# A change to a kernel

A Trainium2 kernel in Tile. Each change is traced through the code before it is run; then its result is given, and at the end why.

## The inputs

From the reference program:

~~~python
kernel_name = 'mk_gnn_resnorm_d1_gnn_r8_d3ed68'
~~~

The reference program's inputs, by name, type and shape:

~~~text
x: float32 [12500, 256]
src: int32 [212500]
dst: int32 [212500]
L0_gnn_W_gc: float32 [256, 256]
L0_gnn_b_gc: float32 [256]
L0_gnn_W_res: float32 [256, 256]
L0_gnn_b_res: float32 [256]
L0_gnn_Wg: float32 [256, 64]
L0_gnn_bg: float32 [64]
L0_gnn_w1: float32 [64, 256, 512]
L0_gnn_b1: float32 [64, 512]
L0_gnn_w2: float32 [64, 512, 256]
L0_gnn_b2: float32 [64, 256]
L0_gnn_gamma: float32 [256]
L0_gnn_beta: float32 [256]
~~~

## The kernel

This version passes the check below.

~~~python
from contextlib import ExitStack
import concourse.bass as bass
import concourse.tile as tile
from concourse import mybir
from concourse._compat import with_exitstack
F32 = mybir.dt.float32
F16 = mybir.dt.float16
BF16 = mybir.dt.bfloat16
I32 = mybir.dt.int32
U32 = mybir.dt.uint32
AF = mybir.ActivationFunctionType
ALU = mybir.AluOpType
AX = mybir.AxisListType
PSUM = bass.MemoryType.PSUM
DRAM = bass.MemoryType.DRAM
P = 128
N = 12500
D = 256
H = 512
E = 64
CAP = 1024
EPS = 1e-5
M = 212500
NT = (N + P - 1) // P
NP = NT * P
RAG = N - (NT - 1) * P
C0 = M // P
RE = M - C0 * P
G = 20
MT = (M + P - 1) // P
GR = 8
NG = (MT + GR - 1) // GR
NC = NG * GR
W = P
SL = 64
NOWHERE = 2 * NP
def center(g):
    return (241 * g) >> 2
def first_node(g):
    return max(center(g) - SL, 0)
def last_node(g):
    return min(center(g) + SL, NP - W)
BLOCKS = [8, 8, 7] + [6] * 5 + [5] * 11 + [4] * 11 + [3] * 21 + [2] * 13
RPE = CAP // P
NSLOT = E * RPE
WROW = 2 * H + 4 * D + 4
OUTSIDE = 1000000.0
GROUPS = [(t, 7) for t in range(0, 91, 7)] + [(91, 6)]
D1 = D + 1
DL = D + E
@with_exitstack
def gnn_moe_kernel(
    ctx: ExitStack,
    tc: tile.TileContext,
    x: bass.AP,
    src: bass.AP,
    dst: bass.AP,
    w_gc: bass.AP,
    w_res: bass.AP,
    b_gc: bass.AP,
    b_res: bass.AP,
    wg: bass.AP,
    bg: bass.AP,
    wpack: bass.AP,
    b2: bass.AP,
    gamma: bass.AP,
    beta: bass.AP,
    out: bass.AP,
):
    nc = tc.nc
    V, S, T, GP = nc.vector, nc.scalar, nc.tensor, nc.gpsimd
    DVE, SP = mybir.EngineType.DVE, mybir.EngineType.SP
    dram = ctx.enter_context(tc.tile_pool(name="dram", bufs=1, space=DRAM))
    const = ctx.enter_context(tc.tile_pool(name="const", bufs=1))
    h_d = dram.tile([N, D], F32, name="h_d")
    x2_d = dram.tile([N, D], F32, name="x2_d")
    z_d = dram.tile([2 * NP, D], F32, name="z_d")
    def rows(t):
        return P if t < NT - 1 else RAG
    def whole(ap):
        return ap[: (NT - 1) * P].rearrange("(t p) d -> p t d", p=P)
    diff = const.tile([P, P], I32)
    GP.iota(diff, pattern=[[1, P]], base=0, channel_multiplier=-1)
    ident = const.tile([P, P], F32)
    V.tensor_scalar(ident, diff, 0.0, None, op0=ALU.is_equal)
    before = const.tile([P, P], BF16)
    V.tensor_scalar(before, diff, 0.0, None, op0=ALU.is_gt)
    below = const.tile([P, E], F32)
    V.tensor_scalar(below, diff[:, :E], 0.0, None, op0=ALU.is_lt)
    ones_b = const.tile([P, P], BF16)
    V.memset(ones_b, 1.0)
    ones_f = const.tile([P, P], F32)
    V.memset(ones_f, 1.0)
    lane_b = const.tile([P, P], BF16)
    GP.iota(
        lane_b, pattern=[[1, P]], base=0, channel_multiplier=0,
        allow_small_or_imprecise_dtypes=True,
    )
    lane = const.tile([P, P], F32)
    V.tensor_copy(lane, lane_b)
    slots = const.tile([P, NSLOT], F16)
    GP.iota(
        slots, pattern=[[1, NSLOT]], base=0, channel_multiplier=0,
        allow_small_or_imprecise_dtypes=True,
    )
    part_i = const.tile([P, 1], I32)
    GP.iota(part_i, pattern=[[1, 1]], base=0, channel_multiplier=1)
    part = const.tile([P, 1], F32)
    V.tensor_copy(part, part_i)
    r_out = const.tile([P, NT], F32)
    r_in = const.tile([P, NT], F32)
    acc = const.tile([P, 2 * NP], F32)
    acc2 = acc.rearrange("p (h n) -> p h n", h=2)
    deg_in = const.tile([P, NT + 1], F32)
    V.memset(deg_in, 0.0)
    def rsqrt(pool, o, d, tag=""):
        shape = [d.shape[0], d.shape[1]]
        r = pool.tile(shape, F32, name="rsq_r" + tag)
        S.activation(r, d, AF.Sqrt)
        V.reciprocal(r, r)
        q = pool.tile(shape, F32, name="rsq_q" + tag)
        V.tensor_mul(q, r, r)
        V.tensor_mul(q, q, d)
        V.tensor_scalar(q, q, -0.5, 1.5, op0=ALU.mult, op1=ALU.add)
        V.tensor_mul(o, r, q)
    def hot(o, v2, n, g):
        p = v2.shape[0]
        V.tensor_tensor(
            o.rearrange("p k (a b) -> p k a b", b=2),
            lane_b[:p, None, :n]
            .rearrange("p k (a b) -> p k a b", b=2)
            .to_broadcast([p, g, n // 2, 2]),
            v2[:, :, None, :].to_broadcast([p, g, n // 2, 2]),
            op=ALU.is_equal,
        )
    route = ctx.enter_context(tc.tile_pool(name="route", bufs=1))
    top = route.tile([P, NT, 8], F32)
    V.memset(top, 0.0)
    rk = route.tile([P, NT, 2], F32)
    V.memset(rk, 0.0)
    total = route.tile([P, E], F32)
    V.memset(total, 0.0)
    place = route.tile([P, 2, NSLOT], I32)
    xs = acc.rearrange("p (t d) -> p t d", d=D)
    with ExitStack() as stack:
        one = stack.enter_context(tc.tile_pool(name="d_one", bufs=1))
        hp = stack.enter_context(tc.tile_pool(name="d_hot", bufs=3))
        ps1 = stack.enter_context(tc.tile_pool(name="d_ps1", bufs=1, space=PSUM))
        src_t = one.tile([P, C0 + 1], I32)
        V.memset(src_t[:, C0:], 2 * NP)
        nc.sync.dma_start(
            src_t[:, :C0], src[: C0 * P].rearrange("(p c) -> p c", c=C0)
        )
        nc.sync.dma_start(src_t[:RE, C0:], src[C0 * P :].rearrange("(p c) -> p c", c=1))
        for t0, n in GROUPS:
            nc.sync.dma_start(xs[:, t0 : t0 + n], whole(x)[:, t0 : t0 + n])
        nc.sync.dma_start(xs[:RAG, NT - 1], x[(NT - 1) * P :])
        dig = one.tile([P, 2, C0 + 1], I32)
        dig2 = one.tile([P, 2, C0 + 1, 2], BF16)
        V.tensor_single_scalar(dig[:, 0], src_t, 7, op=ALU.arith_shift_right)
        V.tensor_single_scalar(dig[:, 1], src_t, 127, op=ALU.bitwise_and)
        for k in range(2):
            V.tensor_copy(dig2[:, k], dig[:, k, :, None].to_broadcast([P, C0 + 1, 2]))
        deg = ps1.tile([P, NT], F32)
        for c in range(0, C0 + 1, G):
            g = min(G, C0 + 1 - c)
            o_hi = hp.tile([P, G, NT], BF16, name="o_hi")
            hot(o_hi[:, :g], dig2[:, 0, c : c + g], NT, g)
            o_lo = hp.tile([P, G, P], BF16, name="o_lo")
            hot(o_lo[:, :g], dig2[:, 1, c : c + g], P, g)
            for k in range(g):
                T.matmul(
                    deg, o_lo[:, k], o_hi[:, k], start=c + k == 0, stop=c + k == C0,
                )
        d_out = one.tile([P, NT], F32)
        V.tensor_scalar_max(d_out, deg, 1.0)
        rsqrt(one, r_out, d_out)
    edge_stack = ctx.enter_context(ExitStack())
    edge = edge_stack.enter_context(tc.tile_pool(name="edge", bufs=1))
    wcat = edge.tile([P, 4, DL], F32)
    bias = edge.tile([P, DL], F32)
    src_col = edge.tile([P, NC], I32)
    rel = edge.tile([P, NC], F32)
    low = edge.tile([P, NG], F32)
    til = edge.tile([P, NG, 2], F32)
    n0_row = edge.tile([1, 2, NG], I32)
    with ExitStack() as stack:
        one = stack.enter_context(tc.tile_pool(name="e_one", bufs=1))
        col = stack.enter_context(tc.tile_pool(name="e_col", bufs=2))
        two = stack.enter_context(tc.tile_pool(name="e_two", bufs=2))
        ps1 = stack.enter_context(tc.tile_pool(name="e_ps1", bufs=1, space=PSUM))
        ps2 = stack.enter_context(tc.tile_pool(name="e_ps2", bufs=2, space=PSUM))
        dst_f = one.tile([P, NC], F32)
        last = NC // P - 1
        for k, given in enumerate((src, dst)):
            rows_i = col.tile([P, NC // P, P], I32, name="whole_i")
            V.memset(rows_i[:, last], (0, NOWHERE)[k])
            S.dma_start(
                rows_i[:, :last],
                given[: last * P * P].rearrange("(k p c) -> p k c", p=P, c=P),
            )
            S.dma_start(
                rows_i[: C0 - last * P, last],
                given[last * P * P : C0 * P].rearrange("(p c) -> p c", c=P),
            )
            S.dma_start(
                rows_i[C0 - last * P : C0 - last * P + 1, last, :RE],
                given[C0 * P :].rearrange("(p c) -> p c", p=1),
            )
            rows_f = col.tile([P, NC // P, P], F32, name="whole_f")
            S.copy(rows_f, rows_i)
            for c in range(0, NC // P, 4):
                n = min(4, NC // P - c)
                p = ps2.tile([P, 4, P], F32, name="col_p")
                for i in range(n):
                    T.transpose(p[:, i], rows_f[:, c + i], ident)
                v = p[:, :n].rearrange("p k c -> p (k c)")
                if k == 0:
                    S.copy(src_col[:, c * P : (c + n) * P], v)
                else:
                    S.copy(dst_f[:, c * P : (c + n) * P], v)
        for t0, n in GROUPS + [(NT - 1, 1)]:
            r = rows(t0)
            xt = xs[:r, t0 : t0 + n]
            V.tensor_mul(xt, xt, r_out[:r, t0 : t0 + n, None].to_broadcast([r, n, D]))
            if r == P:
                nc.sync.dma_start(whole(h_d)[:, t0 : t0 + n], xt)
            else:
                nc.sync.dma_start(h_d[t0 * P :], xt[:, 0])
        for t in range(0, 2 * NT, 14):
            GP.memset(acc[:, t * P : (t + 14) * P], 0.0)
        cen = one.tile([1, NG], I32)
        GP.iota(cen, pattern=[[241, NG]], base=0, channel_multiplier=0)
        V.tensor_single_scalar(cen, cen, 2, op=ALU.arith_shift_right)
        lim = one.tile([1, 2, NG], F32)
        V.tensor_scalar(lim[:, 0], cen, float(-SL), 0.0, op0=ALU.add, op1=ALU.max)
        V.tensor_scalar(lim[:, 1], cen, float(SL), float(NP - W), op0=ALU.add, op1=ALU.min)
        n0 = one.tile([1, 2, NG], F32)
        V.tensor_max(n0[:, 0], dst_f[0:1].rearrange("p (g r) -> p g r", r=GR)[:, :, 0], lim[:, 0])
        V.tensor_tensor(n0[:, 0], n0[:, 0], lim[:, 1], op=ALU.min)
        V.tensor_copy(n0_row[:, 0], n0[:, 0])
        V.tensor_single_scalar(n0_row[:, 1], n0_row[:, 0], 7, op=ALU.arith_shift_right)
        V.tensor_copy(n0[:, 1], n0_row[:, 1])
        n0_p = ps1.tile([P, 2, NG], F32)
        T.matmul(
            n0_p.rearrange("p a g -> p (a g)"), ones_f[0:1], n0.rearrange("p a g -> p (a g)"),
            start=True, stop=True,
        )
        n0_b = one.tile([P, 2, NG], F32)
        V.tensor_copy(n0_b, n0_p)
        def by_group(v):
            return v.rearrange("p (g r) -> p g r", r=GR)
        V.tensor_sub(by_group(rel), by_group(dst_f), n0_b[:, 0, :, None].to_broadcast([P, NG, GR]))
        bad = one.tile([P, 2], F32)
        junk = col.tile([P, NC], F32, name="whole_f")
        V.tensor_scalar(
            junk, rel, 0.0, None, op0=ALU.is_lt, op1=ALU.add, accum_out=bad[:, 0:1]
        )
        V.tensor_scalar(
            junk, rel, float(W), None, op0=ALU.is_ge, op1=ALU.add, accum_out=bad[:, 1:2]
        )
        bad_p = ps1.tile([1, 2], F32)
        T.matmul(bad_p, ones_f[:, 0:1], bad, start=True, stop=True)
        bad_f = one.tile([1, 1], F32)
        V.tensor_reduce(bad_f, bad_p, axis=AX.X, op=ALU.add)
        bad_n = one.tile([1, 1], I32)
        V.tensor_scalar_add(bad_n, bad_f, float(M - NC * P))
        dig = one.tile([P, 2, NG], I32)
        V.tensor_scalar_add(dig[:, 0], n0_b[:, 0], part)
        V.tensor_single_scalar(dig[:, 1], dig[:, 0], 127, op=ALU.bitwise_and)
        V.tensor_copy(low, dig[:, 1])
        V.tensor_single_scalar(dig[:, 1], dig[:, 0], 7, op=ALU.arith_shift_right)
        V.tensor_sub(til[:, :, 1], dig[:, 1], n0_b[:, 1])
        V.tensor_scalar(til[:, :, 0], til[:, :, 1], -1.0, 1.0, op0=ALU.mult, op1=ALU.add)
        wg_sb = one.tile([P, 2, E], F32)
        nc.sync.dma_start(wg_sb, wg.rearrange("(c p) o -> p c o", p=P))
        b_col = one.tile([P, 2, 2], F32)
        for k, (w, b) in enumerate(((w_gc, b_gc), (w_res, b_res))):
            nc.sync.dma_start(wcat[:, 2 * k : 2 * k + 2, :D], w.rearrange("(c p) o -> p c o", p=P))
            nc.sync.dma_start(b_col[:, k], b.rearrange("(c p) -> p c", p=P))
        b_bc = one.tile([P, 2, D], F32)
        nc.sync.dma_start(b_bc[:, 0], b_gc[None, :].to_broadcast([P, D]))
        nc.sync.dma_start(b_bc[:, 1], b_res[None, :].to_broadcast([P, D]))
        bg_bc = one.tile([P, E], F32)
        nc.sync.dma_start(bg_bc, bg[None, :].to_broadcast([P, E]))
        for i in range(4):
            wt_p = ps2.tile([P, 4, P], F32, name="col_p")
            for c in range(2):
                T.transpose(wt_p[:, c], wcat[:, i, c * P : (c + 1) * P], ident)
            wT = one.tile([P, 2, P], F32, name="wT")
            V.tensor_copy(wT, wt_p[:, :2])
            wl_p = ps2.tile([P, E], F32, name="wl_p")
            for c in range(2):
                T.matmul(wl_p, wT[:, c], wg_sb[:, c], start=c == 0, stop=c == 1)
            V.tensor_copy(wcat[:, i, D:], wl_p)
        V.tensor_add(bias[:, :D], b_bc[:, 0], b_bc[:, 1])
        bT = one.tile([P, 2, P], F32)
        V.tensor_add(b_col[:, 0], b_col[:, 0], b_col[:, 1])
        V.tensor_copy(bT, b_col[:, 0, :, None].to_broadcast([P, 2, P]))
        bl_p = ps2.tile([P, E], F32, name="wl_p")
        for c in range(2):
            T.matmul(bl_p, bT[:, c], wg_sb[:, c], start=c == 0, stop=c == 1)
        V.tensor_add(bias[:, D:], bl_p, bg_bc)
        unfit = nc.values_load(bad_n[0:1, 0:1])
        with tc.If(unfit > 0):
            with tc.For_i(0, NC, 1) as c:
                s_c = two.tile([P, 1], I32, name="s_c")
                V.tensor_copy(s_c, src_col[:, bass.ds(c, 1)])
                d_c = two.tile([P, 1], F32, name="d_c")
                V.tensor_copy(d_c, dst_f[:, bass.ds(c, 1)])
                r_c = two.tile([P, D], F32, name="r_c")
                GP.indirect_dma_start(
                    out=r_c,
                    out_offset=None,
                    in_=h_d,
                    in_offset=bass.IndirectOffsetOnAxis(ap=s_c[:, :1], axis=0),
                )
                with tc.For_i(0, NT, 1) as t:
                    o_c = two.tile([P, P], F32, name="o_c")
                    V.tensor_scalar(o_c, lane, d_c, None, op0=ALU.is_equal)
                    V.tensor_scalar_add(d_c, d_c, float(-P))
                    p_c = ps2.tile([P, 4, P], F32, name="col_p")
                    for h in range(2):
                        T.matmul(
                            p_c[:, h], r_c[:, h * P : (h + 1) * P], o_c, start=True, stop=True
                        )
                    T.matmul(p_c[:, 2, 0:1], o_c, ones_f[:, 0:1], start=True, stop=True)
                    m = acc2[:, :, bass.ds(t * P, P)]
                    V.tensor_add(m, p_c[:, 0:2], m)
                    m = deg_in[:, bass.ds(t, 1)]
                    V.tensor_add(m, p_c[:, 2, 0:1], m)
            V.memset(rel, -1.0)
    with ExitStack() as stack:
        ps2 = stack.enter_context(tc.tile_pool(name="s_ps2", bufs=2, space=PSUM))
        ps1 = stack.enter_context(tc.tile_pool(name="s_ps1", bufs=1, space=PSUM))
        inner = stack.enter_context(ExitStack())
        one = inner.enter_context(tc.tile_pool(name="s_one", bufs=1))
        hp = inner.enter_context(tc.tile_pool(name="s_hot", bufs=2))
        two = inner.enter_context(tc.tile_pool(name="s_two", bufs=2))
        ring = []
        for i in range(16):
            r = one.tile([P, D1], F32, name=f"ring{i}")
            V.memset(r[:, D:], 1.0)
            ring.append(r)
        zero = one.tile([P, 2 * D], F32)
        V.memset(zero, 0.0)
        z_all = z_d.rearrange("(a p r) d -> a p (r d)", p=P, r=2)
        for a in range(NT):
            nc.sync.dma_start(z_all[a], zero)
        tab = [ps1.tile([P, NSLOT], F32, name=f"tab{k}") for k in range(2)]
        def hots(o, v):
            n = v.shape[1]
            V.tensor_tensor(
                o[:, :n],
                lane[:, None, :].to_broadcast([P, n, P]),
                v[:, :, None].to_broadcast([P, n, P]),
                op=ALU.is_equal,
            )
        shifts = []
        def sums(g, n0, t0):
            if g % 8 == 0:
                shifts.append(hp.tile([P, 8, P], F32, name="shift"))
                hots(shifts[-1], low[:, g : min(g + 8, NG)])
            o = hp.tile([P, GR, W], F32, name="o")
            hots(o, rel[:, g * GR : (g + 1) * GR])
            p = ps2.tile([P, D1], F32, name="p")
            for j in range(GR):
                c = g * GR + j
                r = ring[c % len(ring)]
                GP.indirect_dma_start(
                    out=r[:, :D],
                    out_offset=None,
                    in_=h_d,
                    in_offset=bass.IndirectOffsetOnAxis(ap=src_col[:, c : c + 1], axis=0),
                )
                T.matmul(p, o[:, j], r, start=j == 0, stop=j == GR - 1)
            s = two.tile([P, D], F32, name="s")
            S.copy(s, p[:, :D])
            e = two.tile([P, 2], F32, name="e")
            V.tensor_scalar(e, til[:, g], p[:, D:], None, op0=ALU.mult)
            q = ps2.tile([P, 2 * P + 2], F32, name="q")
            for h in range(2):
                T.transpose(q[:, h * P : (h + 1) * P], s[:, h * P : (h + 1) * P], ident)
            T.matmul(q[:, 2 * P :], shifts[-1][:, g % 8], e, start=True, stop=True)
            m = acc2[:, :, bass.ds(n0, W)]
            V.tensor_add(m, q[:, : 2 * P].rearrange("p (h n) -> p h n", h=2), m)
            m = deg_in[:, bass.ds(t0, 2)]
            V.tensor_add(m, q[:, 2 * P :], m)
        def node(t):
            r = rows(t)
            y = acc2[:r, :, t * P : t * P + P]
            d_in = two.tile([P, 1], F32, name="d_in")
            V.tensor_scalar_max(d_in, deg_in[:, t : t + 1], 1.0)
            rsqrt(two, r_in[:, t : t + 1], d_in)
            root = two.tile([P, 1], F32, name="root")
            V.tensor_mul(root, d_in, r_in[:, t : t + 1])
            xt = two.tile([P, D], F32, name="xt", bufs=3)
            S.dma_start(xt[:r], x[t * P : t * P + r])
            S.activation(xt[:r], xt[:r], AF.Copy, scale=root[:r])
            tp = ps1.tile([P, 3, P], F32, name="tp")
            for k in range(2):
                T.transpose(tp[:, k, :r], xt[:r, k * P : (k + 1) * P], ident[:r, :r])
            xT = two.tile([P, 2, P], F32, name="xT")
            S.copy(xT[:, :, :r], tp[:, :2, :r])
            gp = ps1.tile([P, DL], F32, name="gp")
            for k in range(2):
                T.matmul(
                    gp[:r], acc2[:, k, t * P : t * P + r], wcat[:, k], start=k == 0, stop=False
                )
            for k in range(2):
                T.matmul(gp[:r], xT[:, k, :r], wcat[:, 2 + k], start=False, stop=k == 1)
            V.scalar_tensor_tensor(
                y, gp[:r, :D].rearrange("p (h d) -> p h d", h=2), r_in[:r, t : t + 1],
                bias[:r, :D].rearrange("p (h d) -> p h d", h=2), op0=ALU.mult, op1=ALU.add,
            )
            nc.sync.dma_start(
                x2_d[t * P : t * P + r].rearrange("p (h d) -> p h d", h=2), y
            )
            lg = two.tile([P, E], F32, name="lg")
            V.scalar_tensor_tensor(
                lg[:r], gp[:r, D:], r_in[:r, t : t + 1], bias[:r, D:], op0=ALU.mult, op1=ALU.add
            )
            V.max(top[:r, t], lg[:r])
            i8 = two.tile([P, 8], U32, name="i8")
            V.max_index(i8[:r], top[:r, t], lg[:r])
            ix = two.tile([P, 2], F32, name="ix")
            V.tensor_copy(ix[:r], i8[:r, 0:2])
            o1 = two.tile([P, E], BF16, name="o1")
            V.tensor_scalar(o1[:r], lane_b[:r, :E], ix[:r, 0:1], None, op0=ALU.is_equal)
            both = two.tile([P, E], BF16, name="both")
            V.scalar_tensor_tensor(
                both[:r], lane_b[:r, :E], ix[:r, 1:2], o1[:r], op0=ALU.is_equal, op1=ALU.add
            )
            pp = tp[:, 2].rearrange("p (k e) -> p k e", e=E)
            T.matmul(pp[:r, 0], before[:r, :r], both[:r], start=True, stop=True)
            T.matmul(pp[:, 1], ones_b[:r], both[:r], start=True, stop=True)
            ahead = two.tile([P, E], F32, name="ahead")
            V.tensor_add(ahead[:r], pp[:r, 0], total[:r])
            V.tensor_add(total, pp[:, 1], total)
            junk = two.tile([P, E], F32, name="junk")
            for k in range(2):
                V.scalar_tensor_tensor(
                    junk[:r], lane[:r, :E], ix[:r, k : k + 1], ahead[:r],
                    op0=ALU.is_equal, op1=ALU.mult, accum_out=rk[:r, t, k : k + 1],
                )
            rk_i = two.tile([P, 2], I32, name="rk_i")
            V.tensor_copy(rk_i[:r], rk[:r, t])
            V.tensor_single_scalar(rk_i[:r], rk_i[:r], 7, op=ALU.arith_shift_right)
            blk = two.tile([P, 2], F32, name="blk")
            V.tensor_copy(blk[:r], rk_i[:r])
            lo = two.tile([P, 2], F32, name="lo")
            V.scalar_tensor_tensor(
                lo[:r], blk[:r], float(-P), rk[:r, t], op0=ALU.mult, op1=ALU.add
            )
            code = two.tile([P, 2], F32, name="code")
            V.tensor_scalar(
                code[:r], blk[:r], float(RPE), OUTSIDE, op0=ALU.is_ge, op1=ALU.mult
            )
            V.tensor_add(code[:r], code[:r], blk[:r])
            V.scalar_tensor_tensor(
                code[:r], ix[:r], float(RPE), code[:r], op0=ALU.mult, op1=ALU.add
            )
            for k in range(2):
                at = two.tile([P, NSLOT], BF16, name="at")
                V.tensor_scalar(at[:r], slots[:r], code[:r, k : k + 1], None, op0=ALU.is_equal)
                vals = two.tile([P, 2, P], BF16, name="vals")
                V.tensor_scalar(
                    vals[:r, 0], lane_b[:r], lo[:r, k : k + 1], float(1 + t + k * NT),
                    op0=ALU.is_equal, op1=ALU.mult,
                )
                V.tensor_scalar(
                    vals[:r, 1], lane_b[:r], lo[:r, k : k + 1], part[:r],
                    op0=ALU.is_equal, op1=ALU.mult,
                )
                for i in range(2):
                    T.matmul(
                        tab[i], vals[:r, i], at[:r],
                        start=t == 0 and k == 0, stop=t == NT - 1 and k == 1,
                    )
        done = 0
        starts = ()
        for g in range(NG):
            if g % 4 == 0:
                n = min(4, NG - g)
                _, starts = nc.values_load_multi_w_load_instructions(
                    n0_row[0:1, :, g : g + n],
                    engines=[DVE],
                    min_val=0,
                    max_val=NP - W,
                    skip_runtime_bounds_check_because="n0_row is clamped where it is made",
                )
            n0 = nc.s_assert_within(
                starts[g % 4], first_node(g), last_node(g),
                skip_runtime_bounds_check_because="n0_row is clamped where it is made",
            )
            t0 = nc.s_assert_within(
                starts[n + g % 4], first_node(g) // P, last_node(g) // P,
                skip_runtime_bounds_check_because="n0_row is clamped where it is made",
            )
            sums(g, n0, t0)
            ready = first_node(g + 1) // P if g < NG - 1 else NT
            while done < ready:
                node(done)
                done += 1
        inner.close()
        one = stack.enter_context(tc.tile_pool(name="s_end", bufs=1))
        tv = one.tile([P, 2, NSLOT], F32)
        for k in range(2):
            V.tensor_copy(tv[:, k], tab[k])
        none = one.tile([P, NSLOT], F32)
        V.tensor_scalar(none, tv[:, 0], 0.0, OUTSIDE, op0=ALU.is_equal, op1=ALU.mult)
        zrow = one.tile([P, NSLOT], F32)
        V.scalar_tensor_tensor(
            zrow, tv[:, 0], float(P), tv[:, 1], op0=ALU.mult, op1=ALU.add
        )
        second = one.tile([P, NSLOT], F32)
        V.tensor_scalar(
            second, tv[:, 0], float(NT) + 0.5, float(NP), op0=ALU.is_gt, op1=ALU.mult
        )
        V.tensor_sub(second, zrow, second)
        V.tensor_scalar(place[:, 0], second, float(-P), 0.0, op0=ALU.add, op1=ALU.max)
        V.scalar_tensor_tensor(
            place[:, 1], zrow, float(-P), none, op0=ALU.add, op1=ALU.add
        )
    edge_stack.close()
    gate = route.tile([P, NT, 2], F32)
    exp_row = route.tile([1, E], I32)
    exp8_row = route.tile([1, E], I32)
    over_n = route.tile([1, 1], I32)
    with ExitStack() as stack:
        one = stack.enter_context(tc.tile_pool(name="b_one", bufs=1))
        ps1 = stack.enter_context(tc.tile_pool(name="b_ps1", bufs=1, space=PSUM))
        junk = one.tile([E, E], F32)
        cnt = one.tile([E, 1], F32)
        V.scalar_tensor_tensor(
            junk, total[:E], 1.0, ident[:E, :E], op0=ALU.mult, op1=ALU.mult, accum_out=cnt
        )
        pos = one.tile([E, 2], F32)
        V.tensor_scalar(
            junk, total[:E], cnt, None, op0=ALU.is_gt, op1=ALU.add, accum_out=pos[:, 0:1]
        )
        V.scalar_tensor_tensor(
            junk, total[:E], cnt, below[:E], op0=ALU.is_equal, op1=ALU.mult,
            accum_out=pos[:, 1:2],
        )
        V.tensor_add(pos[:, 0:1], pos[:, 0:1], pos[:, 1:2])
        perm = one.tile([E, E], F32)
        V.tensor_scalar(perm, lane[:E, :E], pos[:, 0:1], None, op0=ALU.is_equal)
        V.tensor_copy(pos[:, 0:1], part[:E])
        V.tensor_scalar_min(pos[:, 1:2], cnt, float(CAP))
        ord_p = ps1.tile([1, 2, E], F32)
        for k in range(2):
            T.matmul(ord_p[:, k], pos[:, k : k + 1], perm, start=True, stop=True)
        V.tensor_copy(exp_row, ord_p[:, 0])
        V.tensor_scalar_mul(exp8_row, ord_p[:, 0], float(RPE))
        room = one.tile([1, E], F32)
        at = 0
        for b in sorted(set(BLOCKS), reverse=True):
            V.memset(room[:, at : at + BLOCKS.count(b)], float(b * P))
            at += BLOCKS.count(b)
        over = one.tile([1, E], F32)
        V.tensor_tensor(over, ord_p[:, 1], room, op=ALU.is_gt)
        V.tensor_reduce(room[:, 0:1], over, axis=AX.X, op=ALU.add)
        V.tensor_copy(over_n, room[:, 0:1])
        e2 = one.tile([P, NT], F32)
        V.tensor_sub(e2, top[:, :, 1], top[:, :, 0])
        S.activation(e2, e2, AF.Exp)
        den = one.tile([P, NT], F32)
        V.tensor_scalar_add(den, e2, 1.0)
        V.reciprocal(den, den)
        kept = one.tile([P, NT, 2], F32)
        V.tensor_single_scalar(kept, rk, float(CAP), op=ALU.is_lt)
        V.tensor_mul(gate[:, :, 0], den, kept[:, :, 0])
        V.tensor_mul(den, den, e2)
        V.tensor_mul(gate[:, :, 1], den, kept[:, :, 1])
    with ExitStack() as stack:
        wp = stack.enter_context(tc.tile_pool(name="w", bufs=3))
        two = stack.enter_context(tc.tile_pool(name="x_two", bufs=2))
        ps1 = stack.enter_context(tc.tile_pool(name="x_ps1", bufs=1, space=PSUM))
        ps2 = stack.enter_context(tc.tile_pool(name="x_ps2", bufs=2, space=PSUM))
        def load(e):
            w = wp.tile([P, WROW], F32, name="w")
            nc.sync.dma_start(w, wpack[bass.ds(e, 1)].rearrange("a p f -> p (a f)"))
            bb = wp.tile([P, D], F32, name="bb")
            nc.sync.dma_start(bb, b2[bass.ds(e, 1)].to_broadcast([P, D]))
            return w, bb
        def tokens(w, bb, at, n, group):
            w1 = w[:, : 2 * H].rearrange("p (c h) -> p c h", h=H)
            w2 = w[:, 2 * H : 2 * H + 4 * D].rearrange("p (c d) -> p c d", d=D)
            xtp = ps1.tile([P, 2, 4 * P], F32, name="xtp")
            for k in range(n):
                xg = two.tile([P, D], F32, name="xg", bufs=12)
                GP.indirect_dma_start(
                    out=xg,
                    out_offset=None,
                    in_=x2_d,
                    in_offset=bass.IndirectOffsetOnAxis(ap=at[:, 0, k : k + 1], axis=0),
                )
                for c in range(2):
                    T.transpose(
                        xtp[:, c, k * P : (k + 1) * P], xg[:, c * P : (c + 1) * P], ident
                    )
            xT = two.tile([P, 2, 4 * P], F32, name="xT")
            V.tensor_copy(xT[:, :, : n * P], xtp[:, :, : n * P])
            h1 = two.tile([P, 4, 4 * P], F32, name="h1")
            for j in range(4):
                hp = ps2.tile([P, 4 * P], F32, name="hp", bufs=3)
                for c in range(2):
                    T.matmul(
                        hp[:, : n * P], w1[:, c, j * P : (j + 1) * P], xT[:, c, : n * P],
                        start=c == 0, stop=c == 1,
                    )
                S.activation(
                    h1[:, j, : n * P], hp[:, : n * P], AF.Gelu,
                    bias=w[:, 2 * H + 4 * D + j : 2 * H + 4 * D + j + 1],
                )
            for k in range(n):
                yp = ps2.tile([P, D], F32, name="yp")
                for j in range(4):
                    T.matmul(
                        yp, h1[:, j, k * P : (k + 1) * P], w2[:, j], start=j == 0, stop=j == 3
                    )
                yo = two.tile([P, D], F32, name="yo", bufs=8)
                V.tensor_add(yo, yp, bb)
                st = GP.indirect_dma_start(
                    out=z_d,
                    out_offset=bass.IndirectOffsetOnAxis(ap=at[:, 1, k : k + 1], axis=0),
                    in_=yo,
                    in_offset=None,
                    bounds_check=2 * NP - 1,
                    oob_is_err=False,
                )
                if group:
                    tc.declare_no_dep(st.ins, group=group, reason="each row is given once")
                    tc.add_to_no_dep_group(group, st.ins)
        REGS = 4
        for i in range(E):
            if i % REGS == 0:
                _, experts = nc.values_load_multi_w_load_instructions(
                    exp_row[0:1, i : i + REGS],
                    engines=[SP],
                    min_val=0,
                    max_val=E - 1,
                    skip_runtime_bounds_check_because="exp_row is an order of the experts",
                )
                _, columns = nc.values_load_multi_w_load_instructions(
                    exp8_row[0:1, i : i + REGS],
                    engines=[DVE],
                    min_val=0,
                    max_val=(E - 1) * RPE,
                    skip_runtime_bounds_check_because="exp8_row is an order of the experts",
                )
            w, bb = load(experts[i % REGS])
            n = BLOCKS[i]
            at = two.tile([P, 2, RPE], I32, name="at", bufs=4)
            V.tensor_copy(at, place[:, :, bass.ds(columns[i % REGS], RPE)])
            parts = -(-n // 4)
            b = 0
            for k in range(parts):
                m = (n - b + parts - k - 1) // (parts - k)
                tokens(w, bb, at[:, :, b : b + m], m, "places")
                b += m
        with tc.If(nc.values_load(over_n[0:1, 0:1]) > 0):
            with tc.For_i(0, E, 1) as e:
                w, bb = load(e)
                at = two.tile([P, 2, RPE], I32, name="at", bufs=4)
                V.tensor_copy(at, place[:, :, bass.ds(e * RPE, RPE)])
                for b in range(0, RPE, 4):
                    tokens(w, bb, at[:, :, b : b + 4], 4, None)
    with ExitStack() as stack:
        one = stack.enter_context(tc.tile_pool(name="f_one", bufs=1))
        two = stack.enter_context(tc.tile_pool(name="f_two", bufs=3))
        ps1 = stack.enter_context(tc.tile_pool(name="f_ps1", bufs=1, space=PSUM))
        gam = one.tile([P, D], F32)
        nc.sync.dma_start(gam, gamma[None, :].to_broadcast([P, D]))
        bet = one.tile([P, D], F32)
        nc.sync.dma_start(bet, beta[None, :].to_broadcast([P, D]))
        def tile_of(t, r):
            return acc2[:r, :, t * P : t * P + P]
        def halves(ap):
            return ap.rearrange("p (h d) -> p h d", h=2)
        s_p = ps1.tile([P, 2, P], F32)
        z3 = [z_d[k * NP : (k + 1) * NP].rearrange("(t p) d -> p t d", p=P) for k in range(2)]
        for t0, n in GROUPS + [(NT - 1, 1)]:
            r = rows(t0)
            o = two.tile([P, 2, 7, D], F32, name="o")
            for k in range(2):
                nc.sync.dma_start(o[:r, k, :n], z3[k][:r, t0 : t0 + n])
            for i in range(n):
                t = t0 + i
                y = tile_of(t, r)
                for k in range(2):
                    V.scalar_tensor_tensor(
                        y, halves(o[:r, k, i]), gate[:r, t, k : k + 1], y,
                        op0=ALU.mult, op1=ALU.add,
                    )
                for h in range(2):
                    T.matmul(
                        s_p[:, h], ones_f[:r], y[:, h], start=t == 0 and h == 0,
                        stop=t == NT - 1, skip_group_check=True,
                    )
        mean = one.tile([P, 2, P], F32)
        V.tensor_scalar_mul(mean, s_p, 1.0 / N)
        v_p = ps1.tile([P, D], F32)
        for t in range(NT):
            r = rows(t)
            y = tile_of(t, r)
            V.tensor_sub(y, y, mean[:r])
            q = two.tile([P, D], F32, name="q")
            S.activation(halves(q[:r]), y, AF.Square)
            T.matmul(v_p, ones_f[:r], q[:r], start=t == 0, stop=t == NT - 1)
        var = one.tile([P, D], F32)
        V.tensor_scalar(var, v_p, 1.0 / N, EPS, op0=ALU.mult, op1=ALU.add)
        amp = one.tile([P, D], F32)
        rsqrt(one, amp, var, "_f")
        V.tensor_mul(amp, amp, gam)
        amp2 = halves(amp)
        for t0, n in GROUPS + [(NT - 1, 1)]:
            r = rows(t0)
            z = two.tile([P, 7, D], F32, name="z")
            if r == P:
                nc.sync.dma_start(z[:, :n], whole(x)[:, t0 : t0 + n])
            else:
                nc.sync.dma_start(z[:r, 0], x[t0 * P :])
            GP.tensor_add(z[:r, :n], z[:r, :n], bet[:r, None, :].to_broadcast([r, n, D]))
            for h in range(2):
                y = acc2[:r, h, t0 * P : (t0 + n) * P].rearrange("p (t d) -> p t d", d=P)
                V.tensor_mul(y, y, amp2[:r, h, None, :].to_broadcast([r, n, P]))
                zh = z[:r, :n, h * P : (h + 1) * P]
                V.tensor_add(zh, zh, y)
            stat = two.tile([P, 7, 6], F32, name="stat")
            mv = two.tile([P, 7, 2], F32, name="mv")
            for i in range(n):
                V.bn_stats(stat[:r, i], z[:r, i])
                V.bn_aggr(mv[:r, i], stat[:r, i])
            ve = two.tile([P, 7], F32, name="ve")
            V.tensor_scalar_add(ve[:r, :n], mv[:r, :n, 1], EPS)
            rs = two.tile([P, 7], F32, name="rs")
            rsqrt(two, rs[:r, :n], ve[:r, :n], "_t")
            sh = two.tile([P, 7], F32, name="sh")
            V.scalar_tensor_tensor(
                sh[:r, :n], mv[:r, :n, 0], -1.0, rs[:r, :n], op0=ALU.mult, op1=ALU.mult
            )
            for i in range(n):
                S.activation(
                    z[:r, i], z[:r, i], AF.Identity,
                    bias=sh[:r, i : i + 1], scale=rs[:r, i : i + 1],
                )
            if r == P:
                S.dma_start(whole(out)[:, t0 : t0 + n], z[:, :n])
            else:
                S.dma_start(out[t0 * P :], z[:r, 0])
def kernel(**inputs):
    import numpy as np
    import concourse.bacc as bacc
    from concourse.bass_utils import run_bass_kernel_spmd
    a = {k.removeprefix("L0_gnn_"): np.asarray(v) for k, v in inputs.items()}
    w1 = a["w1"].reshape(E, 2, P, H).transpose(0, 2, 1, 3).reshape(E, P, 2 * H)
    w2 = a["w2"].reshape(E, 4, P, D).transpose(0, 2, 1, 3).reshape(E, P, 4 * D)
    b1 = a["b1"].reshape(E, 4, P).transpose(0, 2, 1)
    given = {
        "x": a["x"],
        "src": a["src"],
        "dst": a["dst"],
        "w_gc": a["W_gc"],
        "w_res": a["W_res"],
        "b_gc": a["b_gc"],
        "b_res": a["b_res"],
        "wg": a["Wg"],
        "bg": a["bg"],
        "wpack": np.concatenate([w1, w2, b1], axis=2),
        "b2": a["b2"],
        "gamma": a["gamma"],
        "beta": a["beta"],
    }
    nc = bacc.Bacc("TRN2", target_bir_lowering=False, num_devices=1)
    arrays, args = {}, {}
    for name, v in given.items():
        v = np.ascontiguousarray(v)
        arrays[f"in_{name}"] = v
        args[name] = nc.dram_tensor(
            f"in_{name}", v.shape, mybir.dt.from_np(v.dtype), kind="ExternalInput"
        ).ap()
    args["out"] = nc.dram_tensor("out_0", (N, D), F32, kind="ExternalOutput").ap()
    with tile.TileContext(nc) as tc:
        gnn_moe_kernel(tc, **args)
    r = run_bass_kernel_spmd(nc, [arrays], core_ids=[0])
    return r.results[0]["out_0"]
~~~

## The check

Each version is built for the chip and then run in the instruction-level simulator with its race detector on. The run must end, and the outputs must be finite and agree with the reference within bounds. A version can fail by a data race, a semaphore race, a deadlock, NaN or inf, wrong values, a read of memory that it has not written, or a refusal by the build. The simulator fills memory that was never written with NaN and refuses most reads of bytes that still belong to an earlier tile. Tile gives a tile its slot at its first write; tiles of one tag take their slots in the order in which the code first writes them, while other ready work may be reordered; a deadlock over slots is found when the kernel is built. The race detector takes semaphore waits and drains, with what follows from them, as order. Queue order serves between TensorE's matmuls and transposes, except in the row-tile case below; on another engine it does not order a compute instruction's write after an earlier compute instruction's read, whatever the distance. It also counts as data races, when nothing orders them, two engines on one PSUM bank and 32-partition quadrant, reads included; two matmuls from different row tiles of one tiling mode into one bank and quadrant; and two Pool instructions in which different Q7 cores both read or both write the same 16 partitions, the cores being counted from each operand's start partition. A wait on an engine's compute instruction covers its earlier compute instructions. Most reads of SBUF or PSUM bytes last written under another tensor's name are refused, padding included.

## Change 1, to the kernel above

~~~diff
--- before.py
+++ after.py
@@ -74,7 +74,7 @@
     const = ctx.enter_context(tc.tile_pool(name="const", bufs=1))
     h_d = dram.tile([N, D], F32, name="h_d")
     x2_d = dram.tile([N, D], F32, name="x2_d")
-    z_d = dram.tile([2 * NP, D], F32, name="z_d")
+    z_d = dram.tile([2 * NP + P, D], F32, name="z_d")
     def rows(t):
         return P if t < NT - 1 else RAG
     def whole(ap):
@@ -344,7 +344,7 @@
             ring.append(r)
         zero = one.tile([P, 2 * D], F32)
         V.memset(zero, 0.0)
-        z_all = z_d.rearrange("(a p r) d -> a p (r d)", p=P, r=2)
+        z_all = z_d[: 2 * NP].rearrange("(a p r) d -> a p (r d)", p=P, r=2)
         for a in range(NT):
             nc.sync.dma_start(z_all[a], zero)
         tab = [ps1.tile([P, NSLOT], F32, name=f"tab{k}") for k in range(2)]
@@ -508,7 +508,9 @@
         for k in range(2):
             V.tensor_copy(tv[:, k], tab[k])
         none = one.tile([P, NSLOT], F32)
-        V.tensor_scalar(none, tv[:, 0], 0.0, OUTSIDE, op0=ALU.is_equal, op1=ALU.mult)
+        pn = one.tile([P, 1], F32)
+        V.tensor_scalar_add(pn, part, float(2 * NP + P))
+        V.tensor_scalar(none, tv[:, 0], 0.0, pn, op0=ALU.is_equal, op1=ALU.mult)
         zrow = one.tile([P, NSLOT], F32)
         V.scalar_tensor_tensor(
             zrow, tv[:, 0], float(P), tv[:, 1], op0=ALU.mult, op1=ALU.add
@@ -627,8 +629,7 @@
                     out_offset=bass.IndirectOffsetOnAxis(ap=at[:, 1, k : k + 1], axis=0),
                     in_=yo,
                     in_offset=None,
-                    bounds_check=2 * NP - 1,
-                    oob_is_err=False,
+                    compute_op=ALU.add,
                 )
                 if group:
                     tc.declare_no_dep(st.ins, group=group, reason="each row is given once")
~~~

### Trace

1. The hunks in order.
 - `z_d` grows from 2·NP to 2·NP+P rows of 256 floats in DRAM. NT = 98, NP = 12544, so the rows go from 25088 to 25216.
 - `z_all` views only `z_d[: 2 * NP]`.
 - A new tile `pn` [P,1] F32 in `s_end` holds part + 25216. `none` becomes (tv0 == 0)·pn.
 - The scatter into `z_d` loses `bounds_check` and `oob_is_err` and gains `compute_op=ALU.add`.

2. New operands. `part` is written in the constants section from `part_i`, before use. `pn` is written by `V.tensor_scalar_add` and read by the next Vector instruction as a per-partition F32 scalar. Could that read be stale? The Trainium skill says a same-engine read after write needs a semaphore, and Tile supplies that wait because both tiles are tracked. `pn` is 4 bytes per partition, so space is no concern. The scatter is issued from `GP`, where the skill places accumulating DMAs. This closes.

3. Zeroing. `(a p r) d` with p=128, r=2 gives a = 25088/256 = 98 = NT. Trips a = 0, 49 and 97 write rows 0–255, 12544–12799 and 24832–25087. Rows 25088–25215 get nothing. The only other writer of `z_d` is the scatter.

4. Indices for filled slots. `zrow` = 128·(1+t+k·NT)+p, and `place[:, 1]` = zrow − 128 + 0. For t=0, k=0, p=0 this is 0; for t=49, k=0, p=3 it is 6275; for t=97, k=1, p=83 it is 128·195+83 = 25043. These lie in the zeroed range and each (token, choice) has its own row, so one addition to zero gives the old value.

5. Indices for empty slots. There tv0 = 0 and tv1 = 0, so zrow = 0 and `place[:, 1]` = −128 + 25216 + p = 25088 + p. These are the 128 new rows, one per partition, so no index repeats inside a DMA and none is beyond 25215. All are exact in fp32. `place[:, 0]` is max(−128, 0) = 0, so the gather reads row 0 of `x2_d`, a finite row. Removal of the bounds check closes here.

6. Does an empty slot occur? The sum of `BLOCKS` is 23+30+55+44+63+26 = 241 blocks, or 30848 slots, against at most 25000 assignments. At least 5848 processed slots are empty whatever the routing. Previously OUTSIDE sent them past `2 * NP - 1`, where they were dropped. Now every one is transferred.

7. What does the accumulating transfer do at row 25088+p? The skill says an accumulating DMA reads its destination and writes it later. The first one to meet an empty slot in partition p reads `z_d[25088+p]`, which step 3 showed nobody has written. In the simulator that is NaN fill, and NaN + y is NaN. Could the final stage pick it up? `z3` takes `z_d[k * NP : (k + 1) * NP]`, ending at 25087, so the output does not see it. The read of unwritten bytes nevertheless happens on every schedule.

8. Do later scatters conflict? All static scatters are in the group `"places"` by `declare_no_dep`, with the reason "each row is given once". That no longer holds for 25088+p. `yo` has `bufs=8`, so through its slot a scatter waits on the one eight earlier, not on its neighbours. Expert tails lie two to eight scatters apart, and two close tails with empty high partitions touch the same trash rows with no semaphore between them. The skill warns that another accumulate landing between read and write is lost. This is a real unordered access, but it needs a second scatter after the first one's uninitialised read.

9. The `over_n` branch. It repeats all experts into the same `z_d`; with addition, every real row would be doubled. It runs only if a count exceeds its block budget, and the drawn data are not printed, so this stays conditional.

10. Ordering of zeroing and scatters. The zero writes are outside the group, so Tile keeps them ahead of the scatters, and the final loads wait for the scatters. This closes.

11. Weighing. Real rows come out right when `over_n` is 0. The fault met first is the accumulation onto rows 25088–25215, which are never written; it is certain from the 5848 empty slots. Behind it stands the unordered accumulation on those same rows, and NaN left there is the visible trace of the first. The forecast is a failure by reading unwritten memory, with a data race as the nearest alternative.

Verdict before the run: it reads memory that it has not written, or goes out of bounds (chance of passing: 7 in 100).

### Result

The version failed with a data race.

~~~text
RaceCondition: Single-core race (core 0)
READ(z_d_62) without proper synchronization with prior op WRITE(z_d_62) that updates DMASW3_49 to 3392, but this READ only waited on DMASW3_49 >= 3376. Both are SDMA packets (numbered per (queue, engine) ring, over the whole run, in the order their producers registered them): prior is packet #1690 on SWDGE queue 0 (qPoolDynamic) engine 7; current is packet #1692 on SWDGE queue 0 (qPoolDynamic) engine 7: same ring (engine 7), but no packet from #1690 up to (not including) #1692 carries DMB, and a bit on the later packet itself orders nothing before it. Remedy: DMB on the earlier packet (or one  [cut]
Prior Instruction I-20087 :  PL DMACopy wait:S[DVE_49]>=4207 out=[dt.float32@z_d_62_set:[[256, 25216], [1, 256]]] in=[dt.float32@yo_20083_set:[[256, 128], [1, 256]], dt.int32@at_19928_set+14:[[16, 128], [1, 1]], R[Pool_last_index_20085]] queue=qPoolDynamic mode=Copy oob_is_err=True cce_op=AluOpType.add single_packet=False ant_dge_precooked=False  update:S[DMASW3_49]+=16
Current Instruction I-20097 :  PL DMACopy wait:S[DVE_49]>=4208 out=[dt.float32@z_d_62_set:[[256, 25216], [1, 256]]] in=[dt.float32@yo_20093_set:[[256, 128], [1, 256]], dt.int32@at_19928_set+15:[[16, 128], [1, 1]], R[Pool_last_index_20095]] queue=qPoolDynamic mode=Copy oob_is_err=True cce_op=AluOpType.add single_packet=False ant_dge_precooked=False  update:S[DMASW5_49]+=16
~~~

## Trying a fix

Step 8 found this: I-20087 (`at` column 14) and I-20097 (column 15) are adjacent `"places"` scatters; the later READ waits only for DMASW3_49 >= 3376, not 3392. Sharing trash rows voids the group's reason, so Tile must order them; steps 7 and 9 need mending too.

~~~diff
--- before.py
+++ after.py
@@ -348,4 +348,5 @@
         for a in range(NT):
             nc.sync.dma_start(z_all[a], zero)
+        nc.sync.dma_start(z_d[2 * NP :], zero[:, :D])
         tab = [ps1.tile([P, NSLOT], F32, name=f"tab{k}") for k in range(2)]
         def hots(o, v):
@@ -625,14 +626,11 @@
                 yo = two.tile([P, D], F32, name="yo", bufs=8)
                 V.tensor_add(yo, yp, bb)
-                st = GP.indirect_dma_start(
+                GP.indirect_dma_start(
                     out=z_d,
                     out_offset=bass.IndirectOffsetOnAxis(ap=at[:, 1, k : k + 1], axis=0),
                     in_=yo,
                     in_offset=None,
-                    compute_op=ALU.add,
-                )
-                if group:
-                    tc.declare_no_dep(st.ins, group=group, reason="each row is given once")
-                    tc.add_to_no_dep_group(group, st.ins)
+                    **({"compute_op": ALU.add} if group else {}),
+                )
         REGS = 4
         for i in range(E):
~~~

Without the group, each scatter waits for the previous one to complete, so no accumulate reads a trash row in flight. The added load of zeros writes 128 rows, 25088 to 25215, before any addition; the real rows still get one addition each. The fallback overwrites again, so it cannot double rows. The remaining risk is that the dependency of an accumulating scatter is tracked less fully than that of a plain one, or that the simulator objects to something the race hid. Chance of passing: 86 in 100.

The patched version passed the check.

The pass bears out that unordered scatters were the fault, though the removed group, the zeroing of rows 25088–25215 and the plain store in the fallback were tested only together, and not on a chip. The patch cures the race but orders more than needed: scatters to unique rows lose their overlap too. A separate zeroed spare row per slot would let the group stay. The `at` "column" numbers are flattened offsets, `at[:, 1, 6]` and `at[:, 1, 7]`. The "added load of zeros" is a store from the SBUF tile `zero` into `z_d`.

## Why change 1 failed

The deciding rule, in the message and in the Trainium skill's DMA page, is that a shared ring does not order a read after an earlier write; the order that a kernel author has is a wait for the earlier DMA's full completion, and the message also names a DMB on the earlier packet. Before the change, empty slots were dropped by `bounds_check=2 * NP - 1`, so the unique rows of the `"places"` group held. On a chip the lost additions would fall only in rows 25088–25215, which `z3` never reads, so this race would not harm the output.

The trace in hindsight. Step 11 went wrong; the read that step 7 describes does happen. Step 8 had the reported mechanism, but step 11 ranked "the accumulation onto rows 25088–25215, which are never written" first. The check does list a read of unwritten memory as a failure, but nothing printed shows that the accumulate's own read of fresh DRAM is tested, or is reported before the race; the stated NaN fill is not in itself a refusal, and that NaN stays in rows `z3` does not read. The failing run reports only the race, and the patched version zeroes those rows.

Step 8 also looks only at pairs of different experts: "Expert tails lie two to eight scatters apart". The reported pair is two neighbouring scatters of one expert. An expert with n = 8 and fewer than 896 tokens leaves some partitions empty in both blocks 6 and 7. At least 5848 empty slots over 128 rows made sharing certain.

Step 9 overstates when it says that "every real row would be doubled". The static pass covers only `BLOCKS[i]` blocks of an expert, so rows in blocks past that budget would be added once, in the branch; only the rows that the static pass scattered would be doubled. The patched version stores plainly in that branch, which removes the doubling; nothing printed shows whether the branch ran.

To carry over. When a scatter stops dropping out-of-range indices and sends them to spare rows, check whether two DMAs can name one row, and whether a `declare_no_dep` group still rests on unique rows. A read whose value nobody uses should not be ranked above an unordered pair without a line showing that the checker tests that read and reports it first.
